# A change to a kernel

A Trainium2 kernel in raw Bass. Each change is traced through the code before it is run; then its result is given, and at the end why.

## The inputs

From the reference program:

~~~python
kernel_name = 'mk_dlrm_tower_d1_rec_r8_2e50d0'
~~~

The reference program's inputs, by name, type and shape:

~~~text
dense_ctx: float32 [2048, 16]
ids: int32 [2048, 27]
tbl_0: float32 [1250, 128]
tbl_1: float32 [12500, 128]
tbl_2: float32 [1000, 128]
tbl_3: float32 [1000, 128]
tbl_4: float32 [1250, 128]
tbl_5: float32 [1250, 128]
tbl_6: float32 [1000, 128]
tbl_7: float32 [1000, 128]
tbl_8: float32 [1000, 128]
tbl_9: float32 [125000, 128]
tbl_10: float32 [12500, 128]
tbl_11: float32 [12500, 128]
tbl_12: float32 [1000, 128]
tbl_13: float32 [12500, 128]
tbl_14: float32 [1250, 128]
tbl_15: float32 [12500, 128]
tbl_16: float32 [1000, 128]
tbl_17: float32 [1250, 128]
tbl_18: float32 [1250, 128]
tbl_19: float32 [1000, 128]
tbl_20: float32 [12500, 128]
tbl_21: float32 [1250, 128]
tbl_22: float32 [1000, 128]
tbl_23: float32 [12500, 128]
tbl_24: float32 [1000, 128]
tbl_25: float32 [12500, 128]
tbl_26: float32 [1000, 128]
W_top1: float32 [367, 512]
b_top1: float32 [512]
W_top2: float32 [512, 256]
b_top2: float32 [256]
W_top3: float32 [256, 1]
~~~

## The kernel

This version passes the check below.

~~~python
import concourse.bass as bass
from concourse import mybir
from contextlib import ExitStack
P = 128
BATCH, D = 2048, 128
FEATURES = 27
DENSE = 16
SIZES = [1250, 12500, 1000, 1000, 1250, 1250, 1000, 1000, 1000, 125000, 12500, 12500, 1000, 12500, 1250,
         12500, 1000, 1250, 1250, 1000, 12500, 1250, 1000, 12500, 1000, 12500, 1000]
ONEHOT = [2, 3, 6, 7, 8, 12, 16, 19]
GATHERED = [f for f in range(FEATURES) if f not in ONEHOT]
SLOTS = GATHERED + ONEHOT
NG, NO = len(GATHERED), len(ONEHOT)
BLK = 256
BLOCKS = BATCH // BLK
TILES = BLK // P
QUAD = 4
NQ = BLK // QUAD
PAD = P // QUAD
VOCAB = 1000
CHUNKS = 8
VP = VOCAB // CHUNKS
HALF = CHUNKS // 2
GROUPS = [range(a, min(a + 4, NG)) for a in range(0, NG, 4)]
NGR = len(GROUPS)
PAIRS_OH = NO // 2
QUADS_BANK = 4
UNIT_BANKS = 2
UNIT_Q = QUADS_BANK * UNIT_BANKS
UNITS = NQ // UNIT_Q
UNITS_TILE = UNITS // TILES
SQ = FEATURES * FEATURES
H1, H2 = 512, 256
M1, M2 = H1 // P, H2 // P
MLP_STEPS = M1 + M2 + 1
STRIDE = FEATURES + 1
KMAX = 13
I_CHUNKS = [(0, 9), (9, 18), (18, 26)]
DENSE_HALF = DENSE // 2
DENSE_AT = 9 * KMAX
FAR_AT = 8 * KMAX
K_ROWS = [DENSE_AT + DENSE_HALF, DENSE_AT + DENSE_HALF, FAR_AT + 13]
assert NGR == UNITS_TILE + 1
def build(nc, ids_gather, ids_onehot, dense, tables, w1, b1, w2, b2, w3, y):
    f32, f32r, i32 = mybir.dt.float32, mybir.dt.float32r, mybir.dt.int32
    ALU = mybir.AluOpType
    ACT = mybir.ActivationFunctionType
    dots_dram = nc.dram_tensor("dots_dram", (BLOCKS, SQ, QUAD, NQ), f32).ap()
    with ExitStack() as ctx:
        def sb(name, shape, dt):
            return ctx.enter_context(nc.sbuf_tensor(name, shape, dt))
        def pb(name, shape):
            return ctx.enter_context(nc.psum_tensor(name, shape, f32))
        def sem(name):
            return ctx.enter_context(nc.semaphore(name))
        tab_hi = sb("tab_hi", [P, NO, CHUNKS, D], f32r)
        tab_lo = sb("tab_lo", [P, NO, CHUNKS, D], f32r)
        emb = sb("emb", [P, 2, BLK, PAD], f32)
        rows = sb("rows", [P, TILES, NG, D], f32)
        idx = sb("idx", [P, 2 * TILES, NG], i32)
        idb = sb("idb", [P, 4, BLK], i32)
        mask = sb("mask", [P, 2, HALF, BLK], f32r)
        dots = sb("dots", [P, 2, FEATURES, NQ], f32)
        zT = sb("zT", [P, 2, 3, BLK], f32)
        w1_sb = sb("w1_sb", [P, 3, H1], f32)
        w2_sb = sb("w2_sb", [P, M1, H2], f32)
        w3_sb = sb("w3_sb", [P, M2], f32)
        b1_sb = sb("b1_sb", [P, M1], f32)
        b2_sb = sb("b2_sb", [P, M2], f32)
        h1 = sb("h1", [P, M1, BLK], f32)
        h2 = sb("h2", [P, M2, BLK], f32)
        y_sb = sb("y_sb", [1, 2, BLK], f32)
        ident = sb("ident", [P, P], f32)
        cmp_i = sb("cmp_i", [P, CHUNKS], i32)
        cmp = sb("cmp", [P, CHUNKS], f32)
        staged = emb[0:VP, 1, :, :].rearrange("p a s -> p (a s)").rearrange(
            "p (f n) -> p f n", f=NO)
        tile_ps = pb("tile_ps", [P, 512])
        onehot_ps = pb("onehot_ps", [P, 512])
        dots_ps = pb("dots_ps", [P, 2, UNIT_BANKS, 512])
        mlp_ps = pb("mlp_ps", [P, 2, 512])
        table_in = [sem(f"table_in{f}") for f in range(NO)]
        idx_in = [sem(f"idx_in{k}") for k in range(2 * TILES)]
        idb_in = [sem(f"idb_in{k}") for k in range(4)]
        weights_in = sem("weights_in")
        gathered = [[sem(f"gathered{q}_{g}") for g in range(NGR)] for q in range(TILES)]
        ident_zeroed = sem("ident_zeroed")
        ident_ready = sem("ident_ready")
        cmp_iota = sem("cmp_iota")
        cmp_ready = sem("cmp_ready")
        hi_ready = sem("hi_ready")
        lo_ready = sem("lo_ready")
        pads_zero = sem("pads_zero")
        mask_ready = sem("mask_ready")
        mask_used = sem("mask_used")
        tile_ps_full = sem("tile_ps_full")
        tile_ps_empty = sem("tile_ps_empty")
        onehot_ps_empty = sem("onehot_ps_empty")
        dots_ps_full = sem("dots_ps_full")
        dots_ps_empty_v = sem("dots_ps_empty_v")
        dots_ps_empty_s = sem("dots_ps_empty_s")
        mlp_ps_full = sem("mlp_ps_full")
        mlp_ps_empty = sem("mlp_ps_empty")
        dots_out = [sem(f"dots_out{k}") for k in range(2)]
        z_in = [sem(f"z_in{k}") for k in range(2)]
        MLP_CREDIT, DOTS_CREDIT, Y_CREDIT = MLP_STEPS, 1, 2
        dots_stored = sem("dots_stored")
        y_stored = sem("y_stored")
        y_out = [sem(f"y_out{k}") for k in range(2)]
        block = ctx.enter_context(nc.Block())
        def run_blocks(engine, step):
            step(0, 0, 0)
            with engine.Fori(0, BLOCKS // 2 - 1) as pair:
                step(2 * pair + 1, 1, pair)
                step(2 * pair + 2, 0, pair + 1)
            step(BLOCKS - 1, 1, BLOCKS // 2 - 1)
        def empty_dots(copy, engine, b, parity, u, samples, empty):
            engine.wait_ge(dots_ps_full, UNITS * b + u + 1)
            for s in samples:
                a, z = PAD * s, PAD * s + FEATURES
                src = dots_ps[a:z, u % 2, :, 0:QUADS_BANK * QUAD * FEATURES].rearrange(
                    "p a (c t j) -> p a c t j", c=QUADS_BANK, t=QUAD)[:, :, :, s, :]
                dst = dots[a:z, parity, :, u * UNIT_Q:(u + 1) * UNIT_Q].rearrange(
                    "p j (a c) -> p a c j", a=UNIT_BANKS)
                taken = copy(dst, src)
            taken.then_inc(empty, 1)
        def is_int(x, v):
            return isinstance(x, int) and x == v
        @block.sync
        def _(sp):
            sp.sem_inc(dots_stored, DOTS_CREDIT)
            sp.sem_inc(y_stored, Y_CREDIT)
            def load_idx(b, parity, nth):
                for q in range(TILES):
                    k = parity * TILES + q
                    sp.dma_start(idx[:, k, :], ids_gather[:, bass.ds((b * TILES + q) * NG, NG)]
                                 ).then_inc(idx_in[k], 16)
            def load_idb(b, f):
                sp.dma_start(idb[:, f % 4, :],
                             ids_onehot[f:f + 1, bass.ds(b * BLK, BLK)].broadcast_to([P, BLK])
                             ).then_inc(idb_in[f % 4], 16)
            def store_y(b, parity):
                sp.wait_ge(mlp_ps_empty, MLP_CREDIT + MLP_STEPS * (b + 1))
                sp.dma_start(y[0:1, bass.ds(b * BLK, BLK)], y_sb[0:1, parity, :]).then_inc(y_out[parity], 16)
            load_idx(0, 0, 0)
            for f in range(4):
                load_idb(0, f)
            for f in range(NO):
                for a, z in ((0, 112), (112, VP)):
                    sp.dma_start(staged[a:z, f, :],
                                 tables[ONEHOT[f]].rearrange("(p c) d -> p (c d)", c=CHUNKS)[a:z, :]
                                 ).then_inc(table_in[f], 16)
            row = 0
            for c in range(3):
                sp.dma_start(w1_sb[0:K_ROWS[c], c, :], w1[row:row + K_ROWS[c], :]).then_inc(weights_in, 16)
                row += K_ROWS[c]
            sp.dma_start(w2_sb[:, :, :], w2.rearrange("(m p) n -> p m n", p=P)).then_inc(weights_in, 16)
            sp.dma_start(w3_sb[:, :], w3).then_inc(weights_in, 16)
            sp.dma_start(b1_sb[:, :], b1).then_inc(weights_in, 16)
            sp.dma_start(b2_sb[:, :], b2).then_inc(weights_in, 16)
            for f in range(4, NO + 4):
                sp.wait_ge(mask_ready, 2 * (f - 4) + 2)
                load_idb(f // NO, f % NO)
            def step(b, parity, nth):
                last = is_int(b, BLOCKS - 1)
                if not last:
                    if not is_int(b, 0):
                        sp.wait_ge(tile_ps_full, TILES * NGR * b)
                    load_idx(b + 1, 1 - parity, nth)
                    for f in range(4, NO + 4):
                        sp.wait_ge(mask_ready, 2 * (NO * (b + 1) + f - 4) + 2)
                        load_idb(b + 1 + f // NO, f % NO)
                if not is_int(b, 0):
                    store_y(b - 1, 1 - parity)
                sp.wait_ge(dots_ps_empty_v, UNITS * b + UNITS)
                sp.wait_ge(dots_ps_empty_s, UNITS * b + UNITS)
                square = dots_dram[bass.ds(b, 1), :, :, :].rearrange(
                    "o (i j) s g -> (o i) j s g", j=FEATURES)
                for s in range(QUAD):
                    sp.dma_start(square[:, :, s, :], dots[PAD * s:PAD * s + FEATURES, parity, :, :]
                                 ).then_inc(dots_out[parity], 16)
                if not is_int(b, 0):
                    sp.wait_ge(mlp_ps_empty, MLP_STEPS * b)
                sp.wait_ge(dots_out[parity], 16 * QUAD * (nth + 1))
                sp.sem_inc(dots_stored, 1)
                if not is_int(b, 0):
                    sp.wait_ge(y_out[1 - parity], 16 * (nth + (1 if parity == 1 else 0)))
                    sp.sem_inc(y_stored, 1)
                flat = dots_dram[bass.ds(b, 1), 0:STRIDE * 26, :, :].rearrange(
                    "o (i c) s g -> (o i) c (s g)", c=STRIDE)
                for c, (a, z) in enumerate(I_CHUNKS):
                    sp.dma_start(zT[0:(z - a) * KMAX, parity, c, :], flat[a:z, 1:KMAX + 1, :]
                                 ).then_inc(z_in[parity], 16)
                sp.dma_start(zT[FAR_AT:FAR_AT + 13, parity, 2, :], flat[0:13, KMAX + 1, :]
                             ).then_inc(z_in[parity], 16)
                for c in range(2):
                    sp.dma_start(zT[DENSE_AT:DENSE_AT + DENSE_HALF, parity, c, :],
                                 dense[c * DENSE_HALF:(c + 1) * DENSE_HALF, bass.ds(b * BLK, BLK)]
                                 ).then_inc(z_in[parity], 16)
            run_blocks(sp, step)
            store_y(BLOCKS - 1, 1)
            for k in range(2):
                sp.wait_ge(y_out[k], 16 * (BLOCKS // 2))
            for k in range(4):
                sp.wait_ge(idb_in[k], 16 * (2 * BLOCKS + 1))
        @block.gpsimd
        def _(pool):
            nc.gpsimd.iota(cmp_i[:, :], pattern=[[1, CHUNKS]], base=0, channel_multiplier=CHUNKS
                           ).then_inc(cmp_iota, 1)
            nc.gpsimd.memset(ident[:, :], 0.0).then_inc(ident_zeroed, 1)
            pool.wait_ge(ident_zeroed, 1)
            nc.gpsimd.affine_select(out=ident[:, :], in_=ident[:, :], compare_op=ALU.not_equal, fill=1.0,
                                    base=0, pattern=[[-1, P]], channel_multiplier=1).then_inc(ident_ready, 1)
            groups_read = pool.alloc_register("groups_read")
            idx_count = [pool.alloc_register(f"idx_count{k}") for k in range(2)]
            pool.reg_mov(groups_read, 1)
            for reg in idx_count:
                pool.reg_mov(reg, 16)
            def step(b, parity, nth):
                for q in range(TILES):
                    k = parity * TILES + q
                    for g, group in enumerate(GROUPS):
                        pool.wait_ge(ident_ready, 1)
                        if g == 0:
                            pool.wait_ge(idx_in[k], idx_count[parity])
                        if not is_int(b, 0):
                            pool.wait_ge(tile_ps_full, groups_read)
                            pool.reg_add(groups_read, groups_read, 1)
                        for r in group:
                            nc.gpsimd.indirect_dma_start(
                                rows[:, q, r, :], None, tables[GATHERED[r]][:, :],
                                bass.IndirectOffsetOnAxis(idx[:, k, r:r + 1], 0)).then_inc(gathered[q][g], 16)
                pool.reg_add(idx_count[parity], idx_count[parity], 16)
            run_blocks(pool, step)
        @block.scalar
        def _(act):
            act.sem_inc(mlp_ps_empty, MLP_CREDIT)
            for f in range(NO):
                act.wait_ge(table_in[f], 32)
                nc.scalar.copy(tab_hi[0:VP, f, :, :], staged[:, f, :].rearrange("p (c d) -> p c d", c=CHUNKS)
                               ).then_inc(hi_ready, 1)
            def empty_onehot(b, parity, v):
                act.wait_ge(mask_used, 2 * (NO * b + 2 * v + 2))
                nc.scalar.copy(emb[:, parity, :, NG + 2 * v:NG + 2 * v + 2],
                               onehot_ps[:, :].rearrange("p (k b) -> p b k", k=2)).then_inc(onehot_ps_empty, 1)
            def empty_group(b, parity, q, g):
                act.wait_ge(tile_ps_full, NGR * (TILES * b + q) + g + 1)
                k = len(GROUPS[g])
                nc.scalar.copy(emb[:, parity, q * P:(q + 1) * P, GROUPS[g][0]:GROUPS[g][0] + k],
                               tile_ps[:, 0:k * P].rearrange("p (k b) -> p b k", k=k)
                               ).then_inc(tile_ps_empty, 1)
            def relu(b, m):
                act.wait_ge(mlp_ps_full, MLP_STEPS * b + m // 2 * 2 + 2)
                if m < M1:
                    out, bias, at = h1[:, m, :], b1_sb[:, m:m + 1], m
                else:
                    out, bias, at = h2[:, m - M1, :], b2_sb[:, m - M1:m - M1 + 1], m - M1
                nc.scalar.activation(out, mlp_ps[:, at // 2, at % 2 * BLK:(at % 2 + 1) * BLK], ACT.Relu,
                                     bias=bias).then_inc(mlp_ps_empty, 1)
            def empty_y(b, parity):
                act.wait_ge(mlp_ps_full, MLP_STEPS * b + MLP_STEPS)
                nc.scalar.copy(y_sb[0:1, parity, :].rearrange("p (g s) -> p g s", s=QUAD),
                               mlp_ps[0:1, 1, 0:BLK].rearrange("p (s g) -> p g s", s=QUAD)
                               ).then_inc(mlp_ps_empty, 1)
            for v in range(PAIRS_OH):
                empty_onehot(0, 0, v)
            for g in range(NGR):
                empty_group(0, 0, 0, g)
            act.wait_ge(weights_in, 16 * 7)
            act.wait_ge(pads_zero, 1)
            def step(b, parity, nth):
                first, last = is_int(b, 0), is_int(b, BLOCKS - 1)
                act.wait_ge(dots_stored, b)
                for u in range(UNITS):
                    q, i = u // UNITS_TILE, u % UNITS_TILE
                    empty_dots(nc.scalar.copy, act, b, parity, u, (2, 3), dots_ps_empty_s)
                    if q == 0:
                        empty_group(b, parity, 1, i)
                    elif not last:
                        empty_group(b + 1, 1 - parity, 0, i)
                    if not last and u % 2 == 1:
                        empty_onehot(b + 1, 1 - parity, u // 2)
                    if i == UNITS_TILE - 1:
                        if q == 0:
                            empty_group(b, parity, 1, NGR - 1)
                        elif not last:
                            empty_group(b + 1, 1 - parity, 0, NGR - 1)
                    if not first:
                        if u == 3:
                            for m in range(M1):
                                relu(b - 1, m)
                        if u == 4:
                            for m in range(M1, M1 + M2):
                                relu(b - 1, m)
                        if u == 5:
                            act.wait_ge(y_stored, b)
                            empty_y(b - 1, 1 - parity)
            run_blocks(act, step)
            for m in range(M1 + M2):
                relu(BLOCKS - 1, m)
            act.wait_ge(y_stored, BLOCKS)
            empty_y(BLOCKS - 1, 1)
        @block.vector
        def _(dve):
            nc.vector.memset(emb[:, 0, :, FEATURES:PAD], 0.0)
            dve.wait_ge(cmp_iota, 1)
            nc.vector.tensor_copy(cmp[:, :], cmp_i[:, :]).then_inc(cmp_ready, 1)
            dve.wait_ge(cmp_ready, 1)
            def masks(b, f, ids_before):
                dve.wait_ge(idb_in[f % 4], 16 * (ids_before + 1))
                for h in range(2):
                    n = 2 * (NO * b + f) + h
                    if not (isinstance(n, int) and n < 2):
                        dve.wait_ge(mask_used, n - 1)
                    for c in range(HALF):
                        at = h * HALF + c
                        made = nc.vector.tensor_scalar(mask[0:VP, h, c, :], idb[0:VP, f % 4, :],
                                                       cmp[0:VP, at:at + 1], None, ALU.is_equal)
                    made.then_inc(mask_ready, 1)
            for f in range(NO):
                dve.wait_ge(hi_ready, f + 1)
                nc.vector.tensor_tensor(
                    tab_lo[0:VP, f, :, :].rearrange("p c d -> p (c d)"), staged[:, f, :],
                    tab_hi[0:VP, f, :, :].rearrange("p c d -> p (c d)").bitcast(f32),
                    ALU.subtract).then_inc(lo_ready, 1)
                masks(0, f, f // 4)
            dve.wait_ge(lo_ready, NO)
            nc.vector.memset(emb[:, 1, :, FEATURES:PAD], 0.0).then_inc(pads_zero, 1)
            def step(b, parity, nth):
                last = is_int(b, BLOCKS - 1)
                dve.wait_ge(dots_stored, b)
                for u in range(UNITS):
                    if not last:
                        masks(b + 1, u, (b + 1) * (NO // 4) + u // 4)
                    empty_dots(nc.vector.tensor_copy, dve, b, parity, u, (0, 1), dots_ps_empty_v)
            run_blocks(dve, step)
        @block.tensor
        def _(pe):
            def onehot(b, f):
                if f % 2 == 0 and not (is_int(b, 0) and f == 0):
                    pe.wait_ge(onehot_ps_empty, PAIRS_OH * b + f // 2)
                out = onehot_ps[:, f % 2 * BLK:(f % 2 + 1) * BLK]
                for h in range(2):
                    pe.wait_ge(mask_ready, 2 * (NO * b + f) + h + 1)
                    for c in range(HALF):
                        at = h * HALF + c
                        nc.tensor.matmul(out, tab_hi[0:VP, f, at, :], mask[0:VP, h, c, :],
                                         start=(at == 0), stop=False)
                        done = nc.tensor.matmul(out, tab_lo[0:VP, f, at, :], mask[0:VP, h, c, :],
                                                start=False, stop=(at == CHUNKS - 1))
                    done.then_inc(mask_used, 1)
            def tile_group(b, q, g):
                n = NGR * (TILES * b + q) + g
                if not is_int(n, 0):
                    pe.wait_ge(tile_ps_empty, n)
                pe.wait_ge(gathered[q][g], 16 * len(GROUPS[g]) * (b + 1))
                for i, r in enumerate(GROUPS[g]):
                    done = nc.tensor.transpose(tile_ps[:, i * P:(i + 1) * P], rows[:, q, r, :], ident[:, :])
                done.then_inc(tile_ps_full, 1)
            def dot_unit(b, parity, u):
                n = UNITS * b + u
                if not (isinstance(n, int) and n < 2):
                    pe.wait_ge(dots_ps_empty_v, n - 1)
                    pe.wait_ge(dots_ps_empty_s, n - 1)
                for i in range(UNIT_Q):
                    at = (u * UNIT_Q + i) * QUAD
                    col = i % QUADS_BANK * QUAD * FEATURES
                    done = nc.tensor.matmul(
                        dots_ps[:, u % 2, i // QUADS_BANK, col:col + QUAD * FEATURES].rearrange(
                            "p (t j) -> p t j", t=QUAD),
                        emb[:, parity, at:at + QUAD, :], emb[:, parity, at:at + QUAD, 0:FEATURES],
                        start=True, stop=True)
                done.then_inc(dots_ps_full, 1)
            def layer1(b, parity, nth):
                pe.wait_ge(z_in[parity], 16 * 6 * (nth + 1))
                pe.wait_ge(mlp_ps_empty, MLP_CREDIT + MLP_STEPS * b)
                for m in range(M1):
                    for c in range(3):
                        done = nc.tensor.matmul(mlp_ps[:, m // 2, m % 2 * BLK:(m % 2 + 1) * BLK],
                                                w1_sb[0:K_ROWS[c], c, m * P:(m + 1) * P],
                                                zT[0:K_ROWS[c], parity, c, :], start=(c == 0), stop=(c == 2))
                    done.then_inc(mlp_ps_full, 1)
            def layer2(b):
                pe.wait_ge(mlp_ps_empty, MLP_CREDIT + MLP_STEPS * b + M1)
                for m in range(M2):
                    for c in range(M1):
                        done = nc.tensor.matmul(mlp_ps[:, 0, m * BLK:(m + 1) * BLK],
                                                w2_sb[:, c, m * P:(m + 1) * P], h1[:, c, :],
                                                start=(c == 0), stop=(c == M1 - 1))
                    done.then_inc(mlp_ps_full, 1)
            def layer3(b):
                pe.wait_ge(mlp_ps_empty, MLP_CREDIT + MLP_STEPS * b + M1 + M2)
                for c in range(M2):
                    done = nc.tensor.matmul(mlp_ps[0:1, 1, 0:BLK], w3_sb[:, c:c + 1], h2[:, c, :],
                                            start=(c == 0), stop=(c == M2 - 1))
                done.then_inc(mlp_ps_full, 1)
            for f in range(NO):
                pe.wait_ge(lo_ready, f + 1)
                onehot(0, f)
            pe.wait_ge(ident_ready, 1)
            for g in range(NGR):
                tile_group(0, 0, g)
            pe.wait_ge(weights_in, 16 * 7)
            pe.wait_ge(pads_zero, 1)
            def step(b, parity, nth):
                first, last = is_int(b, 0), is_int(b, BLOCKS - 1)
                def next_tile_group(q, g):
                    if q == 0:
                        tile_group(b, 1, g)
                    elif not last:
                        tile_group(b + 1, 0, g)
                for u in range(UNITS):
                    q, i = u // UNITS_TILE, u % UNITS_TILE
                    if i == 0:
                        pe.wait_ge(tile_ps_empty, NGR * (TILES * b + q + 1))
                        pe.wait_ge(onehot_ps_empty, PAIRS_OH * (b + 1))
                    dot_unit(b, parity, u)
                    next_tile_group(q, i)
                    if not last:
                        onehot(b + 1, u)
                    if i == UNITS_TILE - 1:
                        next_tile_group(q, NGR - 1)
                    if not first:
                        if u == 3:
                            layer1(b - 1, 1 - parity, nth - (1 if parity == 0 else 0))
                        if u == 4:
                            layer2(b - 1)
                        if u == 5:
                            layer3(b - 1)
            run_blocks(pe, step)
            layer1(BLOCKS - 1, 1, BLOCKS // 2 - 1)
            layer2(BLOCKS - 1)
            layer3(BLOCKS - 1)
def pair_column(a, c):
    i, j = min(a, c), max(a, c)
    return j * (j - 1) // 2 + i
def layer1_rows():
    pairs = FEATURES * (FEATURES - 1) // 2
    def pair(row):
        return pair_column(SLOTS[row // FEATURES], SLOTS[row % FEATURES])
    order = []
    for c, (a, z) in enumerate(I_CHUNKS):
        order += [pair(STRIDE * i + k) for i in range(a, z) for k in range(1, KMAX + 1)]
        if c < 2:
            order += [pairs + c * DENSE_HALF + i for i in range(DENSE_HALF)]
    order += [pair(STRIDE * i + KMAX + 1) for i in range(13)]
    return order
def kernel(**inputs):
    import numpy as _np
    import concourse.bacc as _bacc
    from concourse import mybir as _mybir
    from concourse.bass_utils import run_bass_kernel_spmd as _run
    nc = _bacc.Bacc("TRN2", target_bir_lowering=False, num_devices=1)
    ids = _np.asarray(inputs["ids"])
    arrays = {
        "ids_gather": ids.reshape(BATCH // P, P, FEATURES)[:, :, GATHERED].transpose(1, 0, 2).reshape(P, -1),
        "ids_onehot": _np.concatenate([ids[:, ONEHOT].T, ids[:BLK, ONEHOT].T], axis=1),
        "dense": _np.asarray(inputs["dense_ctx"]).reshape(BLOCKS, NQ, QUAD, DENSE).transpose(
            3, 0, 2, 1).reshape(DENSE, BATCH),
        "w1": _np.asarray(inputs["W_top1"])[layer1_rows(), :],
        "b1": _np.asarray(inputs["b_top1"]).reshape(M1, P).T,
        "w2": _np.asarray(inputs["W_top2"]),
        "b2": _np.asarray(inputs["b_top2"]).reshape(M2, P).T,
        "w3": _np.asarray(inputs["W_top3"]).reshape(M2, P).T,
    }
    for f in range(FEATURES):
        arrays[f"tbl_{f}"] = _np.asarray(inputs[f"tbl_{f}"])
    arrays = {k: _np.ascontiguousarray(v) for k, v in arrays.items()}
    aps = {k: nc.dram_tensor(k, v.shape, _mybir.dt.from_np(v.dtype), kind="ExternalInput").ap()
           for k, v in arrays.items()}
    y = nc.dram_tensor("y", (1, BATCH), _mybir.dt.float32, kind="ExternalOutput").ap()
    build(nc, aps["ids_gather"], aps["ids_onehot"], aps["dense"], [aps[f"tbl_{f}"] for f in range(FEATURES)],
          aps["w1"], aps["b1"], aps["w2"], aps["b2"], aps["w3"], y)
    r = _run(nc, [arrays], core_ids=[0])
    return r.results[0]["y"].reshape(BATCH, 1)
~~~

## The check

Each version is built for the chip and then run in the instruction-level simulator with its race detector on. The run must end, and the outputs must be finite and agree with the reference within bounds. A version can fail by a data race, a semaphore race, a deadlock, NaN or inf, wrong values, a read of memory that it has not written, or a refusal by the build. The simulator fills memory that was never written with NaN and refuses most reads of bytes that still belong to an earlier tile.

## Change 1, to the kernel above

~~~diff
--- before.py
+++ after.py
@@ -16,7 +16,9 @@
 TILES = BLK // P
 QUAD = 4
 NQ = BLK // QUAD
-PAD = P // QUAD
+QP = P // QUAD
+TILE_ROW = P * FEATURES
+TILE_END = QP - FEATURES
 VOCAB = 1000
 CHUNKS = 8
 VP = VOCAB // CHUNKS
@@ -55,14 +57,18 @@
             return ctx.enter_context(nc.semaphore(name))
         tab_hi = sb("tab_hi", [P, NO, CHUNKS, D], f32r)
         tab_lo = sb("tab_lo", [P, NO, CHUNKS, D], f32r)
-        emb = sb("emb", [P, 2, BLK, PAD], f32)
+        emb = sb("emb", [P, 2 * TILES, TILE_ROW + TILE_END], f32)
         rows = sb("rows", [P, TILES, NG, D], f32)
         idx = sb("idx", [P, 2 * TILES, NG], i32)
         idb = sb("idb", [P, 4, BLK], i32)
+        idf = sb("idf", [P, 2, 2, BLK], f32)
         mask = sb("mask", [P, 2, HALF, BLK], f32r)
         dots = sb("dots", [P, 2, FEATURES, NQ], f32)
-        zT = sb("zT", [P, 2, 3, BLK], f32)
-        w1_sb = sb("w1_sb", [P, 3, H1], f32)
+        zT = sb("zT", [P, 3, BLK], f32)
+        z_hi = sb("z_hi", [P, 3, BLK], f32r)
+        z_lo = sb("z_lo", [P, 3, BLK], f32r)
+        w1_hi = sb("w1_hi", [P, 3, H1], f32r)
+        w1_lo = sb("w1_lo", [P, 3, H1], f32r)
         w2_sb = sb("w2_sb", [P, M1, H2], f32)
         w3_sb = sb("w3_sb", [P, M2], f32)
         b1_sb = sb("b1_sb", [P, M1], f32)
@@ -71,10 +77,23 @@
         h2 = sb("h2", [P, M2, BLK], f32)
         y_sb = sb("y_sb", [1, 2, BLK], f32)
         ident = sb("ident", [P, P], f32)
+        minus_one = sb("minus_one", [P, 1], f32)
         cmp_i = sb("cmp_i", [P, CHUNKS], i32)
         cmp = sb("cmp", [P, CHUNKS], f32)
-        staged = emb[0:VP, 1, :, :].rearrange("p a s -> p (a s)").rearrange(
-            "p (f n) -> p f n", f=NO)
+        late = emb[:, TILES:2 * TILES, :].rearrange("p t n -> p (t n)")
+        late_tables = TILES * (TILE_ROW + TILE_END) // (CHUNKS * D)
+        staged = [late[0:VP, f * CHUNKS * D:(f + 1) * CHUNKS * D] for f in range(late_tables)]
+        staged += [dots[0:VP, 0, :, :].rearrange("p j g -> p (j g)")[:, 0:CHUNKS * D],
+                   h1[0:VP, :, :].rearrange("p m b -> p (m b)")]
+        assert len(staged) == NO
+        w1_staged = dots[:, 1, :, :].rearrange("p j g -> p (j g)")[:, 0:3 * H1].rearrange(
+            "p (c n) -> p c n", c=3)
+        def emb_tile(parity, q):
+            return emb[:, parity * TILES + q, 0:TILE_ROW].rearrange("p (b s) -> p b s", s=FEATURES)
+        def emb_quads(parity, q, at):
+            row = TILE_ROW + TILE_END
+            start = (parity * TILES + q) * row + at * FEATURES
+            return bass.AP(emb, start, [[2 * TILES * row, P], [FEATURES, QUAD], [1, QP]])
         tile_ps = pb("tile_ps", [P, 512])
         onehot_ps = pb("onehot_ps", [P, 512])
         dots_ps = pb("dots_ps", [P, 2, UNIT_BANKS, 512])
@@ -86,6 +105,7 @@
         gathered = [[sem(f"gathered{q}_{g}") for g in range(NGR)] for q in range(TILES)]
         ident_zeroed = sem("ident_zeroed")
         ident_ready = sem("ident_ready")
+        minus_one_ready = sem("minus_one_ready")
         cmp_iota = sem("cmp_iota")
         cmp_ready = sem("cmp_ready")
         hi_ready = sem("hi_ready")
@@ -102,7 +122,13 @@
         mlp_ps_full = sem("mlp_ps_full")
         mlp_ps_empty = sem("mlp_ps_empty")
         dots_out = [sem(f"dots_out{k}") for k in range(2)]
-        z_in = [sem(f"z_in{k}") for k in range(2)]
+        z_in = sem("z_in")
+        z_split = sem("z_split")
+        z_hi_ready = sem("z_hi_ready")
+        w1_in = sem("w1_in")
+        w1_hi_ready = sem("w1_hi_ready")
+        w1_lo_ready = sem("w1_lo_ready")
+        idf_ready = sem("idf_ready")
         MLP_CREDIT, DOTS_CREDIT, Y_CREDIT = MLP_STEPS, 1, 2
         dots_stored = sem("dots_stored")
         y_stored = sem("y_stored")
@@ -117,7 +143,7 @@
         def empty_dots(copy, engine, b, parity, u, samples, empty):
             engine.wait_ge(dots_ps_full, UNITS * b + u + 1)
             for s in samples:
-                a, z = PAD * s, PAD * s + FEATURES
+                a, z = QP * s, QP * s + FEATURES
                 src = dots_ps[a:z, u % 2, :, 0:QUADS_BANK * QUAD * FEATURES].rearrange(
                     "p a (c t j) -> p a c t j", c=QUADS_BANK, t=QUAD)[:, :, :, s, :]
                 dst = dots[a:z, parity, :, u * UNIT_Q:(u + 1) * UNIT_Q].rearrange(
@@ -143,23 +169,23 @@
                 sp.wait_ge(mlp_ps_empty, MLP_CREDIT + MLP_STEPS * (b + 1))
                 sp.dma_start(y[0:1, bass.ds(b * BLK, BLK)], y_sb[0:1, parity, :]).then_inc(y_out[parity], 16)
             load_idx(0, 0, 0)
-            for f in range(4):
-                load_idb(0, f)
             for f in range(NO):
                 for a, z in ((0, 112), (112, VP)):
-                    sp.dma_start(staged[a:z, f, :],
+                    sp.dma_start(staged[f][a:z, :],
                                  tables[ONEHOT[f]].rearrange("(p c) d -> p (c d)", c=CHUNKS)[a:z, :]
                                  ).then_inc(table_in[f], 16)
+                if f < 4:
+                    load_idb(0, f)
             row = 0
             for c in range(3):
-                sp.dma_start(w1_sb[0:K_ROWS[c], c, :], w1[row:row + K_ROWS[c], :]).then_inc(weights_in, 16)
+                sp.dma_start(w1_staged[0:K_ROWS[c], c, :], w1[row:row + K_ROWS[c], :]).then_inc(w1_in, 16)
                 row += K_ROWS[c]
             sp.dma_start(w2_sb[:, :, :], w2.rearrange("(m p) n -> p m n", p=P)).then_inc(weights_in, 16)
             sp.dma_start(w3_sb[:, :], w3).then_inc(weights_in, 16)
             sp.dma_start(b1_sb[:, :], b1).then_inc(weights_in, 16)
             sp.dma_start(b2_sb[:, :], b2).then_inc(weights_in, 16)
             for f in range(4, NO + 4):
-                sp.wait_ge(mask_ready, 2 * (f - 4) + 2)
+                sp.wait_ge(idf_ready, f - 4 + 1)
                 load_idb(f // NO, f % NO)
             def step(b, parity, nth):
                 last = is_int(b, BLOCKS - 1)
@@ -168,35 +194,32 @@
                         sp.wait_ge(tile_ps_full, TILES * NGR * b)
                     load_idx(b + 1, 1 - parity, nth)
                     for f in range(4, NO + 4):
-                        sp.wait_ge(mask_ready, 2 * (NO * (b + 1) + f - 4) + 2)
+                        sp.wait_ge(idf_ready, NO * (b + 1) + f - 4 + 1)
                         load_idb(b + 1 + f // NO, f % NO)
                 if not is_int(b, 0):
                     store_y(b - 1, 1 - parity)
+                    sp.wait_ge(z_split, b)
+                for c in range(2):
+                    sp.dma_start(zT[DENSE_AT:DENSE_AT + DENSE_HALF, c, :],
+                                 dense[c * DENSE_HALF:(c + 1) * DENSE_HALF, bass.ds(b * BLK, BLK)]
+                                 ).then_inc(z_in, 16)
                 sp.wait_ge(dots_ps_empty_v, UNITS * b + UNITS)
                 sp.wait_ge(dots_ps_empty_s, UNITS * b + UNITS)
                 square = dots_dram[bass.ds(b, 1), :, :, :].rearrange(
                     "o (i j) s g -> (o i) j s g", j=FEATURES)
                 for s in range(QUAD):
-                    sp.dma_start(square[:, :, s, :], dots[PAD * s:PAD * s + FEATURES, parity, :, :]
+                    sp.dma_start(square[:, :, s, :], dots[QP * s:QP * s + FEATURES, parity, :, :]
                                  ).then_inc(dots_out[parity], 16)
-                if not is_int(b, 0):
-                    sp.wait_ge(mlp_ps_empty, MLP_STEPS * b)
                 sp.wait_ge(dots_out[parity], 16 * QUAD * (nth + 1))
+                flat = dots_dram[bass.ds(b, 1), 0:STRIDE * 26, :, :].rearrange(
+                    "o (i c) s g -> (o i) c (s g)", c=STRIDE)
+                for c, (a, z) in enumerate(I_CHUNKS):
+                    sp.dma_start(zT[0:(z - a) * KMAX, c, :], flat[a:z, 1:KMAX + 1, :]).then_inc(z_in, 16)
+                sp.dma_start(zT[FAR_AT:FAR_AT + 13, 2, :], flat[0:13, KMAX + 1, :]).then_inc(z_in, 16)
                 sp.sem_inc(dots_stored, 1)
                 if not is_int(b, 0):
                     sp.wait_ge(y_out[1 - parity], 16 * (nth + (1 if parity == 1 else 0)))
                     sp.sem_inc(y_stored, 1)
-                flat = dots_dram[bass.ds(b, 1), 0:STRIDE * 26, :, :].rearrange(
-                    "o (i c) s g -> (o i) c (s g)", c=STRIDE)
-                for c, (a, z) in enumerate(I_CHUNKS):
-                    sp.dma_start(zT[0:(z - a) * KMAX, parity, c, :], flat[a:z, 1:KMAX + 1, :]
-                                 ).then_inc(z_in[parity], 16)
-                sp.dma_start(zT[FAR_AT:FAR_AT + 13, parity, 2, :], flat[0:13, KMAX + 1, :]
-                             ).then_inc(z_in[parity], 16)
-                for c in range(2):
-                    sp.dma_start(zT[DENSE_AT:DENSE_AT + DENSE_HALF, parity, c, :],
-                                 dense[c * DENSE_HALF:(c + 1) * DENSE_HALF, bass.ds(b * BLK, BLK)]
-                                 ).then_inc(z_in[parity], 16)
             run_blocks(sp, step)
             store_y(BLOCKS - 1, 1)
             for k in range(2):
@@ -235,18 +258,24 @@
         @block.scalar
         def _(act):
             act.sem_inc(mlp_ps_empty, MLP_CREDIT)
-            for f in range(NO):
-                act.wait_ge(table_in[f], 32)
-                nc.scalar.copy(tab_hi[0:VP, f, :, :], staged[:, f, :].rearrange("p (c d) -> p c d", c=CHUNKS)
-                               ).then_inc(hi_ready, 1)
+            def shift_ids(b, f):
+                act.wait_ge(idb_in[f % 4], 16 * (b * (NO // 4) + f // 4 + 1))
+                if not (is_int(b, 0) and f < 2):
+                    act.wait_ge(mask_ready, 2 * (NO * b + f - 1))
+                nc.scalar.copy(idf[0:VP, f % 2, 0, :], idb[0:VP, f % 4, :])
+                nc.scalar.activation(idf[0:VP, f % 2, 1, :], idb[0:VP, f % 4, :], ACT.Identity, bias=minus_one[0:VP, :]
+                                     ).then_inc(idf_ready, 1)
             def empty_onehot(b, parity, v):
                 act.wait_ge(mask_used, 2 * (NO * b + 2 * v + 2))
-                nc.scalar.copy(emb[:, parity, :, NG + 2 * v:NG + 2 * v + 2],
-                               onehot_ps[:, :].rearrange("p (k b) -> p b k", k=2)).then_inc(onehot_ps_empty, 1)
+                for q in range(TILES):
+                    moved = nc.scalar.copy(
+                        emb_tile(parity, q)[:, :, NG + 2 * v:NG + 2 * v + 2],
+                        onehot_ps[:, :].rearrange("p (k b) -> p b k", k=2)[:, q * P:(q + 1) * P, :])
+                moved.then_inc(onehot_ps_empty, 1)
             def empty_group(b, parity, q, g):
                 act.wait_ge(tile_ps_full, NGR * (TILES * b + q) + g + 1)
                 k = len(GROUPS[g])
-                nc.scalar.copy(emb[:, parity, q * P:(q + 1) * P, GROUPS[g][0]:GROUPS[g][0] + k],
+                nc.scalar.copy(emb_tile(parity, q)[:, :, GROUPS[g][0]:GROUPS[g][0] + k],
                                tile_ps[:, 0:k * P].rearrange("p (k b) -> p b k", k=k)
                                ).then_inc(tile_ps_empty, 1)
             def relu(b, m):
@@ -262,17 +291,33 @@
                 nc.scalar.copy(y_sb[0:1, parity, :].rearrange("p (g s) -> p g s", s=QUAD),
                                mlp_ps[0:1, 1, 0:BLK].rearrange("p (s g) -> p g s", s=QUAD)
                                ).then_inc(mlp_ps_empty, 1)
-            for v in range(PAIRS_OH):
-                empty_onehot(0, 0, v)
+            act.wait_ge(minus_one_ready, 1)
+            for f in range(NO):
+                act.wait_ge(table_in[f], 32)
+                nc.scalar.copy(tab_hi[0:VP, f, :, :].rearrange("p c d -> p (c d)"), staged[f]
+                               ).then_inc(hi_ready, 1)
+                shift_ids(0, f)
+                if f >= 3 and f % 2 == 1:
+                    empty_onehot(0, 0, f // 2 - 1)
+            act.wait_ge(w1_in, 16 * 3)
+            for c in range(3):
+                moved = nc.scalar.copy(w1_hi[0:K_ROWS[c], c, :], w1_staged[0:K_ROWS[c], c, :])
+            moved.then_inc(w1_hi_ready, 1)
+            empty_onehot(0, 0, PAIRS_OH - 1)
             for g in range(NGR):
                 empty_group(0, 0, 0, g)
-            act.wait_ge(weights_in, 16 * 7)
+            shift_ids(1, 0)
+            act.wait_ge(weights_in, 16 * 4)
             act.wait_ge(pads_zero, 1)
+            act.wait_ge(w1_lo_ready, 1)
             def step(b, parity, nth):
                 first, last = is_int(b, 0), is_int(b, BLOCKS - 1)
                 act.wait_ge(dots_stored, b)
                 for u in range(UNITS):
                     q, i = u // UNITS_TILE, u % UNITS_TILE
+                    if not last:
+                        if u < UNITS - 1:
+                            shift_ids(b + 1, u + 1)
                     empty_dots(nc.scalar.copy, act, b, parity, u, (2, 3), dots_ps_empty_s)
                     if q == 0:
                         empty_group(b, parity, 1, i)
@@ -285,14 +330,15 @@
                             empty_group(b, parity, 1, NGR - 1)
                         elif not last:
                             empty_group(b + 1, 1 - parity, 0, NGR - 1)
+                            shift_ids(b + 2, 0)
                     if not first:
-                        if u == 3:
+                        if u == 4:
                             for m in range(M1):
                                 relu(b - 1, m)
-                        if u == 4:
+                        if u == 5:
                             for m in range(M1, M1 + M2):
                                 relu(b - 1, m)
-                        if u == 5:
+                        if u == 6:
                             act.wait_ge(y_stored, b)
                             empty_y(b - 1, 1 - parity)
             run_blocks(act, step)
@@ -302,38 +348,58 @@
             empty_y(BLOCKS - 1, 1)
         @block.vector
         def _(dve):
-            nc.vector.memset(emb[:, 0, :, FEATURES:PAD], 0.0)
+            nc.vector.memset(minus_one[:, :], -1.0).then_inc(minus_one_ready, 1)
             dve.wait_ge(cmp_iota, 1)
             nc.vector.tensor_copy(cmp[:, :], cmp_i[:, :]).then_inc(cmp_ready, 1)
             dve.wait_ge(cmp_ready, 1)
-            def masks(b, f, ids_before):
-                dve.wait_ge(idb_in[f % 4], 16 * (ids_before + 1))
+            def masks(b, f):
+                dve.wait_ge(idf_ready, NO * b + f + 1)
                 for h in range(2):
                     n = 2 * (NO * b + f) + h
                     if not (isinstance(n, int) and n < 2):
                         dve.wait_ge(mask_used, n - 1)
-                    for c in range(HALF):
+                    for c in range(0, HALF, 2):
                         at = h * HALF + c
-                        made = nc.vector.tensor_scalar(mask[0:VP, h, c, :], idb[0:VP, f % 4, :],
+                        made = nc.vector.tensor_scalar(mask[0:VP, h, c:c + 2, :], idf[0:VP, f % 2, :, :],
                                                        cmp[0:VP, at:at + 1], None, ALU.is_equal)
                     made.then_inc(mask_ready, 1)
+            def split_z(b):
+                dve.wait_ge(z_in, 16 * 6 * (b + 1))
+                dve.wait_ge(mlp_ps_empty, MLP_CREDIT + MLP_STEPS * b - M2 - 1)
+                for c in range(3):
+                    made = nc.vector.tensor_copy(z_hi[0:K_ROWS[c], c, :], zT[0:K_ROWS[c], c, :])
+                made.then_inc(z_hi_ready, 1)
+                dve.wait_ge(z_hi_ready, b + 1)
+                for c in range(3):
+                    made = nc.vector.tensor_tensor(z_lo[0:K_ROWS[c], c, :], zT[0:K_ROWS[c], c, :],
+                                                   z_hi[0:K_ROWS[c], c, :].bitcast(f32), ALU.subtract)
+                made.then_inc(z_split, 1)
             for f in range(NO):
+                masks(0, f)
                 dve.wait_ge(hi_ready, f + 1)
                 nc.vector.tensor_tensor(
-                    tab_lo[0:VP, f, :, :].rearrange("p c d -> p (c d)"), staged[:, f, :],
+                    tab_lo[0:VP, f, :, :].rearrange("p c d -> p (c d)"), staged[f],
                     tab_hi[0:VP, f, :, :].rearrange("p c d -> p (c d)").bitcast(f32),
                     ALU.subtract).then_inc(lo_ready, 1)
-                masks(0, f, f // 4)
             dve.wait_ge(lo_ready, NO)
-            nc.vector.memset(emb[:, 1, :, FEATURES:PAD], 0.0).then_inc(pads_zero, 1)
+            nc.vector.memset(emb[:, :, TILE_ROW:TILE_ROW + TILE_END], 0.0).then_inc(pads_zero, 1)
+            dve.wait_ge(w1_hi_ready, 1)
+            for c in range(3):
+                made = nc.vector.tensor_tensor(w1_lo[0:K_ROWS[c], c, :], w1_staged[0:K_ROWS[c], c, :],
+                                               w1_hi[0:K_ROWS[c], c, :].bitcast(f32), ALU.subtract)
+            made.then_inc(w1_lo_ready, 1)
+            dve.wait_ge(w1_lo_ready, 1)
             def step(b, parity, nth):
-                last = is_int(b, BLOCKS - 1)
+                first, last = is_int(b, 0), is_int(b, BLOCKS - 1)
                 dve.wait_ge(dots_stored, b)
                 for u in range(UNITS):
                     if not last:
-                        masks(b + 1, u, (b + 1) * (NO // 4) + u // 4)
+                        masks(b + 1, u)
                     empty_dots(nc.vector.tensor_copy, dve, b, parity, u, (0, 1), dots_ps_empty_v)
+                    if not first and u == 3:
+                        split_z(b - 1)
             run_blocks(dve, step)
+            split_z(BLOCKS - 1)
         @block.tensor
         def _(pe):
             def onehot(b, f):
@@ -362,23 +428,26 @@
                 if not (isinstance(n, int) and n < 2):
                     pe.wait_ge(dots_ps_empty_v, n - 1)
                     pe.wait_ge(dots_ps_empty_s, n - 1)
+                q = u // UNITS_TILE
                 for i in range(UNIT_Q):
-                    at = (u * UNIT_Q + i) * QUAD
+                    at = (u % UNITS_TILE * UNIT_Q + i) * QUAD
                     col = i % QUADS_BANK * QUAD * FEATURES
                     done = nc.tensor.matmul(
                         dots_ps[:, u % 2, i // QUADS_BANK, col:col + QUAD * FEATURES].rearrange(
                             "p (t j) -> p t j", t=QUAD),
-                        emb[:, parity, at:at + QUAD, :], emb[:, parity, at:at + QUAD, 0:FEATURES],
+                        emb_quads(parity, q, at), emb_tile(parity, q)[:, at:at + QUAD, :],
                         start=True, stop=True)
                 done.then_inc(dots_ps_full, 1)
-            def layer1(b, parity, nth):
-                pe.wait_ge(z_in[parity], 16 * 6 * (nth + 1))
+            def layer1(b):
+                pe.wait_ge(z_split, b + 1)
                 pe.wait_ge(mlp_ps_empty, MLP_CREDIT + MLP_STEPS * b)
+                parts = [(w1_hi, z_hi), (w1_hi, z_lo), (w1_lo, z_hi)]
                 for m in range(M1):
                     for c in range(3):
-                        done = nc.tensor.matmul(mlp_ps[:, m // 2, m % 2 * BLK:(m % 2 + 1) * BLK],
-                                                w1_sb[0:K_ROWS[c], c, m * P:(m + 1) * P],
-                                                zT[0:K_ROWS[c], parity, c, :], start=(c == 0), stop=(c == 2))
+                        for i, (w, z) in enumerate(parts):
+                            done = nc.tensor.matmul(mlp_ps[:, m // 2, m % 2 * BLK:(m % 2 + 1) * BLK],
+                                                    w[0:K_ROWS[c], c, m * P:(m + 1) * P], z[0:K_ROWS[c], c, :],
+                                                    start=(c == 0 and i == 0), stop=(c == 2 and i == 2))
                     done.then_inc(mlp_ps_full, 1)
             def layer2(b):
                 pe.wait_ge(mlp_ps_empty, MLP_CREDIT + MLP_STEPS * b + M1)
@@ -400,7 +469,8 @@
             pe.wait_ge(ident_ready, 1)
             for g in range(NGR):
                 tile_group(0, 0, g)
-            pe.wait_ge(weights_in, 16 * 7)
+            pe.wait_ge(weights_in, 16 * 4)
+            pe.wait_ge(w1_lo_ready, 1)
             pe.wait_ge(pads_zero, 1)
             def step(b, parity, nth):
                 first, last = is_int(b, 0), is_int(b, BLOCKS - 1)
@@ -421,14 +491,14 @@
                     if i == UNITS_TILE - 1:
                         next_tile_group(q, NGR - 1)
                     if not first:
-                        if u == 3:
-                            layer1(b - 1, 1 - parity, nth - (1 if parity == 0 else 0))
                         if u == 4:
+                            layer1(b - 1)
+                        if u == 5:
                             layer2(b - 1)
-                        if u == 5:
+                        if u == 6:
                             layer3(b - 1)
             run_blocks(pe, step)
-            layer1(BLOCKS - 1, 1, BLOCKS // 2 - 1)
+            layer1(BLOCKS - 1)
             layer2(BLOCKS - 1)
             layer3(BLOCKS - 1)
 def pair_column(a, c):
~~~

### Trace

1. The diff, in order.
- Constants: `PAD` becomes `QP` = 32, `TILE_ROW` = 3456, `TILE_END` = 5.
- Buffers: `emb` repacked to 4 rows of 3461; `idf`, `z_hi`, `z_lo`, `w1_hi`, `w1_lo`, `minus_one` are new; `zT` loses its parity.
- Staging moves: six tables in `late`, one in `dots` parity 0, one in `h1`, and W1 in `dots` parity 1.
- Semaphores: `z_in` becomes single; `z_split`, `z_hi_ready`, `w1_in`, `w1_hi_ready`, `w1_lo_ready`, `idf_ready`, `minus_one_ready` are new.
- SP: `idb` reloads wait on `idf_ready`; zT loads wait on `z_split`; the dense loads come earlier.
- ACT: `shift_ids`, split `empty_onehot`, new startup order, MLP stages one unit later.
- DVE: paired masks, `split_z`, W1 split, pad memset moved.
- PE: overlapping stationary operand, three-product layer 1, later stages.

2. Space per partition. Tables 65536, `emb` 4·3461·4 = 55376, `rows` 19456, `idx` 304, `idb` 4096, `idf` 4096, `mask` 8192, `dots` 13824, z buffers 9216, W1 pair 12288, `w2_sb` 4096, `h1` 4096, `h2` 2048, `y_sb` 2048, `ident` 512, small ones about 100. The total is about 205300 bytes against about 212,800. It fits, with over 7 KiB left. PSUM is unchanged at 8 banks.

3. Do the staging slices fit? `late` has 2·3461 = 6922 elements, and 6922 // 1024 = 6 tables. Adding two gives 8 = `NO`. `dots` parity 0 has 1728 ≥ 1024, and `w1_staged` needs 1536 ≤ 1728. `h1` is exactly 1024. The assertion holds.

4. Does `emb_quads` leave its row or read unwritten bytes? Steps are 27, runs 32. For at = 124 the last sample starts at 127·27 = 3429 and ends at 3461, the row's end. The five bytes-worth of elements past 3456 come from the memset of `TILE_ROW:TILE_ROW + TILE_END`, waited for by `pads_zero`. For earlier quads the overshoot reads slots 0..4 of the next sample in the same tile. PE waits `tile_ps_empty, NGR * (TILES * b + q + 1)` and `onehot_ps_empty, PAIRS_OH * (b + 1)` at each tile's first unit, so the tile is whole. The partition step 4·3461 is one tensor row. Output rows 27..31 of each 32 hold foreign products, and `empty_dots` reads only `QP * s` to `QP * s + FEATURES`. The values stay right.

5. Does ACT overwrite what the overshoot reads? In step b, q = 0, `empty_group(b, parity, 1, i)` writes tile 1 while PE reads tile 0; tile 0's overshoot ends in its own pad. `empty_onehot(b + 1, 1 - parity, ...)` writes the other parity, last read by block b-1; ACT has already passed `dots_ps_full` for block b. Ordered.

6. Is staged data overwritten early? The pad memset hits tile 2's elements 3456..3460, inside `late` table 3. It follows `lo_ready` 8, and each subtract followed its `hi_ready`, so both readers are done. ACT's first parity-1 `emb` write, the first `dots` parity 0 writes and `relu` into `h1` all follow `pads_zero` or DVE's own wait. `dots` parity 1 is written in step 1, after both ACT and DVE wait on `w1_lo_ready`. Each staging slice has separate bytes.

7. The ids path. Let n = 8b + f. `shift_ids` waits `idb_in[f % 4]` for 16·(2b + f//4 + 1): for (0,0) 16, (0,4) 32, (1,0) 48, (8,0) 272, equal to the SP's final 16·17. The reload of a slot waits for `idf_ready` of the previous user, and the increment sits on the second of two ACT reads on a strict FIFO. The `idf` slot waits `mask_ready` 2(n-1), which is masks n-2 complete. Block 8's ids exist because `ids_onehot` appends the first block. At b = 6, `shift_ids(8, 0)` needs `mask_ready` 126 out of 128, reached by masks(7,6).

8. Is the shifted comparison right? Chunk c+1 tests id - 1 == 8p + at, that is id == 8p + at + 1. `idf[0:VP, f % 2, :, :]` and `mask[0:VP, h, c:c + 2, :]` are both [125, 2, 256]. `minus_one` is filled before `minus_one_ready` lets ACT read it. Small ids are exact in fp32.

9. Can startup lock? ACT at f = 3 needs `mask_ready` 4, so masks(0,1), which needs `mask_used` 2 from onehot(0,0). Then `empty_onehot(0, 0, 0)` needs `mask_used` 4, from onehot(0,1), for which DVE has given masks and `lo_ready` 2. PE's onehot(0,2) then has its empty bank. At f = 5 the shift needs masks(0,3), whose `mask_used` 6 comes from onehot(0,2). At f = 7 it needs `mask_ready` 12, whose producer needs onehot(0,4), released by the empty at f = 5. The last pair is drained after W1. No cycle appears.

10. Steady state, step b. ACT at u provides ids u+1 before `empty_dots`, needing masks u-1. DVE at u needs ids u, from ACT's u-1. PE's onehot(b+1,4) needs the pair emptied at u = 3. SP remains in the `idb` loop until ACT's u = 6, then stores y. Meanwhile DVE's `split_z(b - 1)` at u = 3 needs `z_in` 96·b, issued in SP's previous step. PE layer 1 at u = 4 follows it, ACT relus at u = 4, layer 2 and its relus at u = 5, layer 3 and y at u = 6. Each wait looks backwards.

11. Single-buffered z. Before block b's loads SP waits `z_split, b`, so both DVE passes over block b-1 ended. Before rewriting `z_hi`, `split_z(b')` waits credit + 7b' - 3; for b' = 1 this is credit + 4, the four layer-1 relus of block 0, and the last relu follows all layer-1 matmuls. For b' = 0 it is 4, below the credit 7. DVE waits on `z_hi_ready` before its own read-back, as the Trainium skill's VectorE page demands for a same-engine read-after-write. The final `split_z(7)` waits 768 = 96·8.

12. Could `z_in` be met by a later transfer? Six loads per block, and block b+1's loads wait for `z_split` b+1, after the 96(b+1) wait. Dense rows 117..124 and pair rows 0..116 fill 125; chunk 2 fills 104 + 13 = 117. All rows of `K_ROWS` are written. Moving `dots_stored` below the z loads still leaves it after the `dots_out` wait.

13. Layer 1 operands are fp32r on both sides, rounded by ACT or DVE writes, and hi·hi + hi·lo + lo·hi keeps near-fp32 accuracy. `start` is true once per m and `stop` once. The subtracts have both inputs starting at partition 0. No illegal operand is apparent.

14. Weighing: no fault survives. The riskiest new access is the overlapping `emb_quads` read, closed by the full-tile waits and the pad memset before `pads_zero`. The next is the reuse of `zT` and `z_hi`, closed by `z_split` and the credit + 7b - 3 wait. The forecast is a pass, with residual doubt over the builder accepting the hand-built pattern.

Verdict before the run: it passes the check (chance of passing: 85 in 100).

### Result

The version was refused by the build.

~~~text
AssertionError: matmul: the stationary operand (lhsT) lowers to [[13844, 128], [27, 4], [1, 32]], which must be a [K, M] pattern with exactly one free dimension (got 3 dims including the partition dim); slice or rearrange lhsT so its free dims merge (the compiler back end: "RHS AP can only have one free dimension")
  line 500, in _: run_blocks(pe, step)
  line 138, in run_blocks: step(0, 0, 0)
  line 487, in step: dot_unit(b, parity, u)
  line 435, in dot_unit: done = nc.tensor.matmul(
~~~

## Trying a fix

The message says that the free-dimension test on `lhsT` fails at `dot_unit` in `step(0, 0, 0)`. `emb_quads` builds `[[13844, 128], [27, 4], [1, 32]]`: 13844 is 4 * 3461, 27 is `FEATURES`, 32 is `QP`. Two free dims merge only if the outer step equals 32 * 1. Packing `emb` to 27 slots made it 27; the padded rows had merged into 128 columns. Step 4 checked bytes, not this shape. A repair needs one free dim per stationary operand and sample s still at PSUM partition 32 * s. Going back to 32 slots adds 10160 bytes to about 205300, above about 212,800. One matmul per sample, 27 contiguous columns into its own quadrant, keeps the packing. The other printed stationary slices already have one free dim.

~~~diff
--- before.py
+++ after.py
@@ -91,8 +91,4 @@
         def emb_tile(parity, q):
             return emb[:, parity * TILES + q, 0:TILE_ROW].rearrange("p (b s) -> p b s", s=FEATURES)
-        def emb_quads(parity, q, at):
-            row = TILE_ROW + TILE_END
-            start = (parity * TILES + q) * row + at * FEATURES
-            return bass.AP(emb, start, [[2 * TILES * row, P], [FEATURES, QUAD], [1, QP]])
         tile_ps = pb("tile_ps", [P, 512])
         onehot_ps = pb("onehot_ps", [P, 512])
@@ -433,9 +429,10 @@
                     at = (u % UNITS_TILE * UNIT_Q + i) * QUAD
                     col = i % QUADS_BANK * QUAD * FEATURES
-                    done = nc.tensor.matmul(
-                        dots_ps[:, u % 2, i // QUADS_BANK, col:col + QUAD * FEATURES].rearrange(
-                            "p (t j) -> p t j", t=QUAD),
-                        emb_quads(parity, q, at), emb_tile(parity, q)[:, at:at + QUAD, :],
-                        start=True, stop=True)
+                    for s in range(QUAD):
+                        to = col + s * FEATURES
+                        done = nc.tensor.matmul(
+                            dots_ps[QP * s:QP * s + FEATURES, u % 2, i // QUADS_BANK, to:to + FEATURES],
+                            emb_tile(parity, q)[:, at + s, :], emb_tile(parity, q)[:, at + s, :],
+                            start=True, stop=True)
                 done.then_inc(dots_ps_full, 1)
             def layer1(b):
~~~

Each stationary operand is now `[1, 27]`, and each sample's square lands on exactly the rows and columns that `empty_dots` reads for that `s`. All four writes use the full 128 rows, so they share one row tile, and nothing accumulates, so `start=True` is harmless. The last matmul still carries the `dots_ps_full` increment. Space and counts stay the same. The risk is the builder's handling of outputs at partitions 32, 64 and 96, or a later fault that the refusal hid. Chance of passing: 81 in 100.

The patched version passed the check.

The run confirms that the build accepts a 27-column stationary operand and outputs at partitions 32, 64 and 96, and that no later fault was hidden; the patched version was not run on a chip. The patch cures the fault and keeps the packing. It gives up the one matmul per quad for four. Nothing reads the zeros in the `TILE_END` pads now, but `pads_zero` still orders the staging readers before ACT's rewrites.

## Why change 1 failed

The deciding rule, that a matmul's stationary operand has exactly one free dimension, comes from the message. Before the change, `emb[:, parity, at:at + QUAD, :]` took whole samples of `PAD` elements, so the four samples were neighbours without overlap and formed one run of 128. The padding thus served two purposes: it put each sample's square at a 32-partition boundary, and it kept the operand mergeable.

On a chip. The build refuses this version, so no program exists and nothing reaches a chip.

The trace in hindsight. Step 4 tested the new operand for bounds, written bytes, the partition step and the unused output rows, and closed with "The values stay right". Step 13 then wrote "No illegal operand is apparent" after looking at dtypes, `start`/`stop` and partitions. Neither asked whether `[FEATURES, QUAD], [1, QP]` can serve as the stationary side of a matmul, although the old operand stood beside it in the diff for comparison.

Step 14 named this access as the riskiest, yet called it closed by waits and a memset, which answer ordering and not operand form. Its "no fault survives" and its forecast of a pass were therefore false, although it did leave a residual doubt over the builder accepting the hand-built pattern, which is where the refusal came.

Step 4's "five bytes-worth of elements" is wrong: the pad is five fp32 elements, 20 bytes. The space sum in step 2 and the semaphore counts in steps 7, 9 and 11 stand on recount, and the patched version passed with them unchanged.

To carry over. When a repacking changes the pattern of a matmul's stationary operand, check that its free dimensions still merge into one: the outer step must equal the inner step times the inner count. Bounds, initialised bytes and waits do not answer that.
